# A change to a kernel

A Trainium2 kernel in raw Bass. Each change is traced through the code before it is run; then its result is given, and at the end why.

## The inputs

From the reference program:

~~~python
kernel_name = 'mk_gnn_preln_d4_gnn_r16_1cbc2b'
~~~

The reference program's inputs, by name, type and shape:

~~~text
x: float32 [3125, 160]
src: int32 [103125]
dst: int32 [103125]
edge_attr_12: float32 [103125, 12]
edge_attr_16: float32 [103125, 16]
edge_attr_32: float32 [103125, 32]
edge_attr_4: float32 [103125, 4]
node_vec1: float32 [3125, 1]
L0_gnn_W_sc0: float32 [64, 64]
L0_gnn_W_sc1: float32 [32, 32]
L0_gnn_W_l1_0: float32 [64, 64]
L0_gnn_W_l1_1: float32 [32, 32]
L0_gnn_W_fc1: float32 [12, 100]
L0_gnn_W_fc2: float32 [100, 192]
L0_gnn_W_l2_0: float32 [96, 64]
L0_gnn_W_l2_1: float32 [96, 32]
L1_gnn_W1: float32 [64, 8, 64]
L1_gnn_W2: float32 [32, 8, 64]
L1_gnn_W3: float32 [64, 8, 32]
L1_gnn_W4: float32 [32, 8, 32]
L1_gnn_Wm: float32 [160, 160]
L1_gnn_bm: float32 [160]
L1_gnn_Wu: float32 [320, 160]
L1_gnn_bu: float32 [160]
L2_gnn_Wm_ss: float32 [64, 64]
L2_gnn_Wm_vv: float32 [32, 64]
L2_gnn_Wm_sv: float32 [64, 32]
L2_gnn_Wm_vs: float32 [32, 32]
L2_gnn_Lm_s: float32 [64, 64]
L2_gnn_Lm_v: float32 [32, 32]
L2_gnn_Wu_ss: float32 [64, 64, 64]
L2_gnn_Wu_vv: float32 [32, 32, 64]
L2_gnn_Wu_sv: float32 [64, 32, 32]
L2_gnn_Wu_vs: float32 [32, 64, 32]
L2_gnn_Lu_s: float32 [64, 64]
L2_gnn_Lu_v: float32 [32, 32]
L3_gnn_gamma_s: float32 [64]
L3_gnn_beta_s: float32 [64]
L3_gnn_gamma_v: float32 [32]
L3_gnn_Ws_src: float32 [64, 64]
L3_gnn_Wv_src: float32 [32, 32]
L3_gnn_Ws_dst: float32 [64, 64]
L3_gnn_Wv_dst: float32 [32, 32]
L3_gnn_W_rbf: float32 [16, 224]
L3_gnn_W_alpha: float32 [96, 64]
L3_gnn_alpha_dot: float32 [1, 4, 16]
L3_gnn_Ws_val: float32 [96, 64]
L3_gnn_Wv_val: float32 [128, 32]
L3_gnn_Wg: float32 [64, 32]
L3_gnn_w2_ss: float32 [64]
L3_gnn_w2_sv: float32 [64]
L3_gnn_w2_vs: float32 [32]
L3_gnn_w2_vv0: float32 [32]
L3_gnn_w2_vv1: float32 [32]
L3_gnn_Ws_vlin: float32 [96, 64]
L3_gnn_Wv_vlin: float32 [128, 32]
L3_gnn_Wps: float32 [64, 64]
L3_gnn_Wpv: float32 [32, 32]
~~~

## The kernel

This version passes the check below. Parts that the changes do not touch are left out, as marked.

~~~python
import itertools
from contextlib import ExitStack
import numpy as np
import concourse.bass as bass
from concourse import mybir
ALU = mybir.AluOpType
ACT = mybir.ActivationFunctionType
AX = mybir.AxisListType
F32 = mybir.dt.float32
F16 = mybir.dt.float16
I32 = mybir.dt.int32
U32 = mybir.dt.uint32
P = 128
N = 3125
E = 103125
D = 160
CS, CV = 64, 32
NB = -(-N // P)
# ... lines 19 to 32 left out
QUAD = 4
# ... lines 34 to 41 left out
WORDS_D = 36
PAIR = 2
PW = PAIR * WORDS_D
S_DST, S_LOC, S_E4, S_E32 = 0, 1, 2, 6
WORDS_S = 38
# ... lines 47 to 59 left out
class Steps:
    def __init__(self, eng, sem, per=0, base=0):
        self.eng, self.sem, self.per, self.base, self.turn, self.k = eng, sem, per, base, None, 0
    def begin(self, turn):
        self.turn, self.k = turn, 0
    def done(self, ins):
        ins.then_inc(self.sem, 1)
        self.k += 1
        return self.k
    def value(self, k):
        return self.base + k if self.turn is None else self.turn * self.per + (self.base + k)
    def after(self, k=None):
        self.eng.wait_ge(self.sem, self.value(self.k if k is None else k))
    def link(self, ins):
        self.done(ins)
        self.after()
    def end(self):
        assert self.turn is None or self.k == self.per, (self.k, self.per)
# ... lines 78 to 81 left out
def stage_setup(nc, A, K):
    with ExitStack() as ctx:
# ... lines 84 to 90 left out
        with nc.Block() as block:
# ... lines 92 to 100 left out
            def _(act):
                act.wait_ge(cleared, 1)
                n = 0
                for buf, words in ((K["rows_d"], WORDS_D), (K["rows_s"], WORDS_S)):
                    flat = buf.rearrange("(p r) w -> p (r w)", p=P)
# ... lines 106 to 128 left out
                v.done(nc.vector.tensor_scalar(K["ident"][:, :], K["iota_f"][:, 0:P], K["part_f"][:, 0:1], None, ALU.is_equal))
# ... lines 130 to 138 left out
def stage_sort(nc, A, K):
    with ExitStack() as ctx:
# ... lines 141 to 151 left out
        before = sb("before", [P, 4, BINS], F16)
# ... lines 153 to 175 left out
        with nc.Block() as block:
# ... lines 177 to 187 left out
            def _(dve):
# ... lines 189 to 194 left out
                flat = lambda t: t[:, :, :].rearrange("p c t -> p (c t)")
# ... lines 196 to 253 left out
        with ExitStack() as ctx2:
# ... lines 255 to 257 left out
            rows_built, hot, ranked, placed, pos_ready, pool_seen, sent = (
# ... lines 259 to 358 left out
    K = {
        "X": sb("x_nodes", [P, NB, D]), "z": sb("node_attr", [P, NB]), "ident": sb("ident", [P, P]),
        "iota_i": sb("iota_i", [P, 512], I32), "iota_f": sb("iota_f", [P, 512]), "iota_h": sb("iota_h", [P, 512], F16),
        "part_i": sb("part_i", [P, 1], I32), "part_f": sb("part_f", [P, 1]), "part1_f": sb("part1_f", [P, 1]),
        "slot_i": sb("slot_i", [P, 10], I32), "slot_f": sb("slot_f", [P, 10]),
        "lower_h": sb("lower_h", [P, P], F16), "ones_h": sb("ones_h", [P, P], F16), "slotsize_h": sb("slotsize_h", [1, P], F16),
# ... lines 365 to 375 left out
def stage_norm(nc, K, H, tag):
    with ExitStack() as ctx:
# ... lines 378 to 381 left out
        steps, var_ready, std_ready = sem("norm_steps"), sem("var_ready"), sem("std_ready")
# ... lines 383 to 431 left out
                    nc.tensor.transpose(turn[:, 0:P], hb[:, 0:P], K["ident"][:, :])
                    nc.tensor.transpose(turn[0:D - P, P:2 * P], hb[:, P:D], K["ident"][:, :]).then_inc(turned, 1)
# ... lines 434 to 444 left out
def stage_layer0(nc, A, K):
    SIN, COS = float(np.sin(np.pi / 8)), float(np.cos(np.pi / 8))
    RN, NEF = A["L0_gnn_W_fc1"].shape[1], A["L0_gnn_W_fc1"].shape[0]
    WN = 2 * CS + 2 * CV
    MS = CS + CV
    MW = 4 * MS
    QUADS = QUADS_D
    with ExitStack() as ctx:
# ... lines 453 to 456 left out
        bins = sb("bins", [1, 10 * P], I32)
        with ExitStack() as inner:
            sbi = lambda n, s, d=F32: inner.enter_context(nc.sbuf_tensor("l0_" + n, s, d))
# ... lines 460 to 516 left out
        pay = [sb(f"edge_rows{k}", [P, QUAD, WORDS_D]) for k in range(2)]
        xg = [sb(f"source_rows{k}", [P, QUAD, D]) for k in range(2)]
        pay_t, hid = sb("edge_rows_turned", [PW, QUAD // PAIR, P]), sb("hidden", [RN, QUAD * P])
# ... lines 520 to 523 left out
        hot = [sb(f"node_onehot{k}", [P, QUAD, P]) for k in range(2)]
        with ExitStack() as inner:
            ps = lambda n, s: inner.enter_context(nc.psum_tensor("l0_" + n, s, F32))
            semi = inner.enter_context(Semaphores(nc))
            p_turn, p_hid, p_w, p_sum = ps("p_turn", [P, 512]), ps("p_hid", [P, 512]), ps("p_w", [P, QUAD, 256]), ps("p_sum", [P, 2, 512])
            pay_in = [semi(f"pay_in{k}") for k in range(2)]
            xg_in = [semi(f"xg_in{k}") for k in range(2)]
            turned, turn_copied, hid_done, silu_done, w_done, msgs, summed, added, chain, pool_seen, pe_seen = (
                semi(n) for n in ("turned", "turn_copied", "hid_done", "silu_done", "w_done", "msgs", "summed", "added", "msg_steps", "pool_seen", "pe_seen"))
            ITERS = QUADS // 2
            with nc.Block() as block:
# ... lines 535 to 567 left out
                            ins = nc.tensor.transpose(p_turn[0:PW, h * P:(h + 1) * P], pay[k][:, PAIR * h:PAIR * (h + 1), :].rearrange("p s w -> p (s w)"), K["ident"][:, :])
# ... lines 569 to 591 left out
                def _(dve):
                    v = Steps(dve, chain, per=8)
                    bin_reg = dve.alloc_register("l0_bin")
                    def messages(q, k, loaded):
                        v.begin(q)
                        e0 = xg[k][:, :, 0:CS]
                        y0, y1 = pay[k][:, :, D_E4:D_E4 + 1], pay[k][:, :, D_E4 + 1:D_E4 + 4]
# ... lines 599 to 641 left out
        with ExitStack() as inner:
            sbi = lambda n, s, d=F32: inner.enter_context(nc.sbuf_tensor("l0_" + n, s, d))
            ps = lambda n, s: inner.enter_context(nc.psum_tensor("l0_" + n, s, F32))
            semi = inner.enter_context(Semaphores(nc))
# ... lines 646 to 662 left out
                            ins = nc.tensor.transpose(p_t[0:MS, j * P:(j + 1) * P], ab[:, j * MS:(j + 1) * MS], K["ident"][:, :])
# ... lines 664 to 722 left out
                    nc.tensor.transpose(turn[:, 0:P], hb[:, 0:P], K["ident"][:, :])
                    nc.tensor.transpose(turn[0:D - P, P:2 * P], hb[:, P:D], K["ident"][:, :]).then_inc(turned, 1)
# ... lines 725 to 753 left out
                        ins = nc.tensor.transpose(turn[:, col:col + rows], ub[j][:, :], K["ident"][0:rows, 0:rows])
# ... lines 755 to 763 left out
def stage_node_sums(nc, K, table, bins, acc1, acc2, edge_col, channels, products, counts, tag):
    CH = channels + 1
    ITERS = SLOTS_S // BATCH_S
    QB = BATCH_S // QUAD
    X2 = D + 1 - P
    X2_OUT = X2 if counts else CV
    with ExitStack() as ctx:
        sb = lambda n, s, d=F32: ctx.enter_context(nc.sbuf_tensor(tag + "_" + n, s, d))
        ps = lambda n, s: ctx.enter_context(nc.psum_tensor(tag + "_" + n, s, F32))
        sem = ctx.enter_context(Semaphores(nc))
        pay = [sb(f"edge_rows{q}", [P, QUAD, WORDS_S]) for q in range(QB)]
# ... lines 775 to 781 left out
        built, outer, evacuated, contracted, added, pool_seen, hot_done, pe_seen, sp_seen = (
            sem(n) for n in ("built", "outer", "evacuated", "contracted", "added", "pool_seen", "hot_done", "pe_seen", "sp_seen"))
        with nc.Block() as block:
            @block.sync
            def _(sp):
                with sp.Fori(0, ITERS + 1) as it:
                    for q in range(QB):
# ... lines 789 to 793 left out
                        sp.dma_start(pay[q][:, :, :], K["rows_s"][bass.ds(at, QUAD * P), :].rearrange("(s p) w -> p s w", p=P)).then_inc(pay_in[q], 16)
            @block.gpsimd
            def _(pool):
                with pool.Fori(0, ITERS + 1) as it:
                    for q in range(QB):
# ... lines 799 to 802 left out
                        for s in range(QUAD):
                            pool.indirect_dma_start(xg[q][:, s, :], None, table,
                                                    bass.IndirectOffsetOnAxis(ap=pay[q][:, s, S_DST:S_DST + 1].bitcast(U32), axis=0)).then_inc(xg_in[q], 16)
# ... lines 806 to 808 left out
            def _(dve):
                regs = [dve.alloc_register(f"s_bin{channels}_{s}") for s in range(BATCH_S)]
                def build(it, q):
                    dve.wait_ge(pay_in[q], it * 16 + 16)
                    dve.wait_ge(outer, it * BATCH_S + QUAD * (q + 1))
                    hot = eh[q][:, :, channels, :]
                    nc.vector.tensor_tensor(hot, free(K["iota_f"][:, 1:2], [0, QUAD], [1, G]),
                                            free(pay[q][:, 0, S_LOC:S_LOC + 1], [WORDS_S, QUAD], [0, G]), ALU.is_equal).then_inc(hot_done, 1)
                    dve.wait_ge(hot_done, it * QB + (q + 1))
                    nc.vector.tensor_tensor(eh[q][:, :, 0:channels, :],
                                            free(pay[q][:, 0, edge_col:edge_col + 1], [WORDS_S, QUAD], [1, channels], [0, G]),
                                            free(hot, [CH * G, QUAD], [0, channels], [1, G]), ALU.mult).then_inc(built, 1)
# ... lines 821 to 838 left out
            def _(pe):
                pe.sem_inc(outer, BATCH_S)
                with pe.Fori(0, ITERS) as it:
                    for q in range(QB):
                        pe.wait_ge(built, it * QB + (QB + q + 1))
                        pe.sem_inc(pe_seen, 1)
                        pe.wait_ge(xg_in[q], it * (16 * QUAD) + 16 * QUAD)
                        pe.sem_inc(pe_seen, 1)
# ... lines 847 to 853 left out
                    pe.sem_inc(pe_seen, 1)
                    pe.wait_ge(added, it * BATCH_S + 1)
                    pe.sem_inc(pe_seen, 1)
# ... lines 857 to 865 left out
            def _(act):
                act.sem_inc(evacuated, 2)
                with act.Fori(0, ITERS) as it:
                    for j in range(BATCH_S):
                        act.wait_ge(outer, it * BATCH_S + (BATCH_S + j + 1))
                        nc.scalar.copy(z1[:, :, j, :], p1[:, j % 2, 0:CH * G].rearrange("p (c n) -> p c n", n=G))
                        nc.scalar.copy(z2[:, :, j, :], p2[0:X2, j % 2, 0:CH * G].rearrange("p (c n) -> p c n", n=G)).then_inc(evacuated, 1)
def stage_layer1(nc, A, K):
    NS = 8
    R2, RT = 2.0 ** -0.5, 3.0 ** -0.5
    with ExitStack() as ctx:
# ... lines 877 to 887 left out
        with ExitStack() as inner:
            sbi = lambda n, s, d=F32: inner.enter_context(nc.sbuf_tensor("l1_" + n, s, d))
# ... lines 890 to 893 left out
            bins = sbi("bins", [1, 10 * P], I32)
# ... lines 895 to 957 left out
        with ExitStack() as inner:
            sbi = lambda n, s, d=F32: inner.enter_context(nc.sbuf_tensor("l1_" + n, s, d))
            ps = lambda n: inner.enter_context(nc.psum_tensor("l1_" + n, [P, 512], F32))
            semi = inner.enter_context(Semaphores(nc))
# ... lines 962 to 966 left out
            taken, agg, agg_copied, upd, upd_copied = (semi(n) for n in ("taken", "agg", "agg_copied", "upd", "upd_copied"))
            with nc.Block() as block:
# ... lines 969 to 994 left out
                def _(act):
                    act.sem_inc(upd_copied, 1)
                    with act.Fori(0, NP // NC_W) as c:
# ... lines 998 to 1000 left out
                        nc.scalar.copy(ag2[:, :], pa2[0:CV, 0:NC_W]).then_inc(agg_copied, 1)
                        act.wait_ge(upd, c + 2)
                        nc.scalar.activation(ut1[:, n], pu1[:, 0:NC_W], ACT.Identity, bias=bu1[:, 0:1])
                        nc.scalar.activation(ut2[:, n], pu2[0:CV, 0:NC_W], ACT.Identity, bias=bu2[:, 0:1]).then_inc(upd_copied, 1)
        stage_back(nc, K, H, [(ut1, P, 0), (ut2, CV, P)], "l1b")
def stage_layer2(nc, A, K):
    R3, R8, R32 = 3.0 ** -0.5, CS ** -0.5, CV ** -0.5
    with ExitStack() as ctx:
# ... lines 1009 to 1011 left out
        with ExitStack() as inner:
            sbi = lambda n, s, d=F32: inner.enter_context(nc.sbuf_tensor("l2_" + n, s, d))
# ... lines 1014 to 1020 left out
            bins = sbi("bins", [1, 10 * P], I32)
# ... lines 1022 to 1073 left out
        with ExitStack() as inner:
            sbi = lambda n, s, d=F32: inner.enter_context(nc.sbuf_tensor("l2_" + n, s, d))
            semi = inner.enter_context(Semaphores(nc))
# ... lines 1077 to 1086 left out
            w_in, w_steps = semi("w_in2"), semi("w_steps2")
# ... lines 1088 to 1090 left out
            steps = []
# ... lines 1092 to 1107 left out
            arrived = {g: semi(f"{g}_in") for g in loads}
            made, used, seen, upd, upd_copied = (semi(n) for n in ("made", "used", "seen", "upd", "upd_copied"))
            with nc.Block() as block:
                @block.scalar
                def _(act):
# ... lines 1113 to 1124 left out
                    with act.Fori(0, NB) as t:
                        act.wait_ge(upd, t + 1)
                        nc.scalar.copy(U[:, bass.ds(t, 1), :].rearrange("p o f -> p (o f)"), p_u[:, 0:D]).then_inc(upd_copied, 1)
                @block.sync
                def _(sp):
# ... lines 1130 to 1134 left out
                    def free_to_load(group, t):
                        sp.wait_ge(made, t * STEPS + last_use[group])
                        sp.sem_inc(seen, 1)
                    with sp.Fori(0, NB) as t:
# ... lines 1139 to 1141 left out
                        sp.sem_inc(seen, 1)
# ... lines 1143 to 1184 left out
                def _(pe):
                    pe.sem_inc(used, STEPS)
                    with pe.Fori(0, NB) as t:
                        pe.wait_ge(upd_copied, t + 1)
                        pe.sem_inc(seen, 1)
                        pe.wait_ge(made, t * STEPS + (STEPS + 1))
                        pe.sem_inc(seen, 1)
                        pe.wait_ge(arrived["lin"], t * 32 + 32)
                        pe.sem_inc(seen, 1)
# ... lines 1194 to 1199 left out
                        for m, (_, _, _, weights, cols) in enumerate(steps):
                            pe.wait_ge(made, t * STEPS + (STEPS + m + 1))
                            pe.sem_inc(seen, 1)
# ... lines 1203 to 1214 left out
HEADS, AS, AV = 4, 16, 8
HW = AS + 3 * AV + 1
NEVER = 1e30
def stage_equivariant_norm(nc, K, H, S, gs, bs, gv):
    with ExitStack() as ctx:
# ... lines 1220 to 1223 left out
        steps, squares_ready, roots_ready = sem("norm_steps"), sem("squares_ready"), sem("roots_ready")
# ... lines 1225 to 1228 left out
        with nc.Block() as block:
# ... lines 1230 to 1252 left out
            def _(act):
                act.wait_ge(squares_ready, 1)
                nc.scalar.activation(var[:, :], var[:, :], ACT.Sqrt, bias=eps[:, 0:1], scale=1.0 / CS)
                nc.scalar.activation(rms[:, :], rms[:, :], ACT.Sqrt, bias=eps[:, 0:1], scale=1.0 / CV).then_inc(roots_ready, 1)
def stage_layer3(nc, A, K):
    W3 = lambda n: A["L3_gnn_" + n]
    PAIRS = SLOTS_D // PAIR
    TURN = 4
    TURNS = -(-(PAIRS + 3) // TURN) * TURN
    MS, FW, WN = CS + CV, 4 * P, 2 * CS + 3 * CV
    LEAD = 3 * PAIR
    with ExitStack() as ctx:
# ... lines 1265 to 1268 left out
        w_rbf = sb("w_rbf", [PW, PAIR, WN])
# ... lines 1270 to 1272 left out
        bins = sb("bins", [1, LEAD + 10 * P], I32)
        sel, apart = sb("sel", [3 * HEADS, HEADS, P], BF16), sb("apart", [P, P], BF16)
        wp1, wp2 = sb("wp1", [P, D]), sb("wp2", [CV, D])
        ident_b = sb("ident_b", [P, P], BF16)
        tab_d = sb("table_dst", [P, NB, D])
        with ExitStack() as inner:
            sbi = lambda n, s, d=F32: inner.enter_context(nc.sbuf_tensor("l3_" + n, s, d))
# ... lines 1280 to 1291 left out
            with nc.Block() as block:
# ... lines 1293 to 1323 left out
                def _(dve):
# ... lines 1325 to 1328 left out
                    nc.vector.memset(w_rbf[:, :, :], 0.0).then_inc(w_clear, 1)
# ... lines 1330 to 1333 left out
                    v.done(nc.vector.tensor_copy(ident_b[:, :], K["ident"][:, :]))
                    v.done(nc.vector.tensor_scalar(apart[:, :], K["ident"][:, :], 1.0, NEVER, ALU.subtract, ALU.mult))
# ... lines 1336 to 1353 left out
                def _(pe):
                    pe.wait_ge(w_loaded, 1)
                    nc.tensor.transpose(p_t[0:CS, 0:MS], w_a[0:MS, CS:2 * CS], K["ident"][0:MS, 0:MS]).then_inc(w_turned, 1)
# ... lines 1357 to 1359 left out
                def _(act):
                    act.wait_ge(w_turned, 1)
                    nc.scalar.copy(val_t[:, :], p_t[0:CS, 0:MS]).then_inc(w_copied, 1)
# ... lines 1363 to 1371 left out
        acc, top = sb("sums", [P, NB, HEADS, HW]), sb("maxima", [P, NB, HEADS])
        with ExitStack() as inner:
            sbi = lambda n, s, d=F32: inner.enter_context(nc.sbuf_tensor("l3_" + n, s, d))
            ps = lambda n, s, d=F32: inner.enter_context(nc.psum_tensor("l3_" + n, s, d))
            semi = inner.enter_context(Semaphores(nc))
            four = lambda n, s, d=F32: [sbi(f"{n}{u}", s, d) for u in range(4)]
            two = lambda n, s, d=F32: [sbi(f"{n}{u}", s, d) for u in range(2)]
            pay, xg = four("edge_rows", [P, PAIR, WORDS_D]), four("source_rows", [P, PAIR, D])
            hot = four("node_onehot", [P, PAIR, P])
            hot_t, hot_tb = four("onehot_turned", [P, PAIR * P]), four("onehot_turned_b", [P, PAIR * P], BF16)
            pay_t = sbi("edge_rows_turned", [PW, P])
            msg = sbi("message", [P, PAIR, D])
            us, uv = sbi("weighted_s", [P, PAIR, 2, CS]), sbi("weighted_v", [P, PAIR, 3, 3, CV])
            F, G_ = two("product1", [P, PAIR, 4, P]), two("product2", [P, PAIR, 4, P])
# ... lines 1386 to 1388 left out
            th, sg, val_v = sbi("half_tanh", [P, PAIR, MS]), sbi("twice_sigmoid", [P, PAIR, MS]), sbi("val_v", [P, PAIR, 3, CV])
            slope, leaky, lsum = sbi("slope", [P, PAIR, CS]), sbi("leaky", [P, PAIR, CS]), sbi("logits", [P, PAIR, HEADS])
            none = sbi("empty_row", [P, PAIR])
            logit = two("logits_kept", [P, PAIR, HEADS])
            rest = sbi("rest", [P, PAIR, 2, HEADS])
            a3, a3_t = sbi("logit_parts", [P, PAIR, 3, HEADS], BF16), sbi("logit_parts_turned", [3 * HEADS, PAIR * P], BF16)
            qm, mn, drop, shrink = (sbi(n, [P, HEADS]) for n in ("pair_max", "new_max", "max_step", "shrink"))
            ea, Z = sbi("weight_logits", [P, PAIR, HEADS]), sbi("weighted", [P, PAIR, HEADS, HW])
            p_f = ps("p_front", [P, 512])
            p_a3 = p_f[0:3 * HEADS, 3 * P:4 * P].bitcast(BF16)
            p_w, p_d = ps("p_weights", [P, PAIR, 256]), ps("p_dst", [P, 512])
            p_t = [ps(f"p_turn{u}", [P, 512]) for u in range(2)]
            p_a, p_h, p_m = ps("p_logits_values", [P, PAIR, 256]), ps("p_heads", [P, 512]), ps("p_max", [P, 2, PAIR * P])
            heads = lambda s: p_h[:, s * D:(s + 1) * D].rearrange("p (h c) -> p h c", h=HEADS)
# ... lines 1403 to 1419 stand in the diff
                def _(sp):
                    sp.wait_ge(m["cleared"], 1)
                    def load(it, u):
                        for n in rows_readers:
                            sp.wait_ge(m[n], value(n, it, u, -3))
                            sp.sem_inc(m["sp_seen"], 1)
                        r = (it * TURN + u) * (PAIR * P)
                        sp.dma_start(pay[u][:, :, :], K["rows_d"][bass.ds(r, PAIR * P), :].rearrange("(s p) w -> p s w", p=P)).then_inc(pay_in[u], 16)
                    with sp.Fori(0, TURNS // TURN) as it:
                        for u in range(TURN):
                            load(it, u)
                    load(TURNS // TURN, 0)
                @block.gpsimd
                def _(pool):
                    TT = nc.gpsimd.tensor_tensor
                    def wait(n, v):
                        pool.wait_ge(m[n], v)
                        pool.sem_inc(m["pool_seen"], 1)
                    def gather(u, loaded):
                        pool.wait_ge(pay_in[u], loaded)
                        pool.sem_inc(m["pool_seen"], 1)
                        for s in range(PAIR):
                            pool.indirect_dma_start(xg[u][:, s, :], None, K["table0"],
                                                    bass.IndirectOffsetOnAxis(ap=pay[u][:, s, D_SRC:D_SRC + 1].bitcast(U32), axis=0)).then_inc(xg_in[u], 16)
                    def cross(v, n, w, pay_, out, done):
                        y1 = lambda i, *d: free(pay_[:, 0, D_E4 + 1 + i:D_E4 + 2 + i], [WORDS_D, PAIR], *d)
                        there, back = crossed[n], crossed_back[n]
                        v.done(TT(there[:, :, 0:2, :], w(1, 2), y1(2, [1, 2], [0, CV]), ALU.mult))
                        v.done(TT(there[:, :, 2, :], w(0, 1)[:, :, 0, :], y1(1, [0, CV]), ALU.mult))
                        v.done(TT(back[:, :, 0, :], w(2, 1)[:, :, 0, :], y1(1, [0, CV]), ALU.mult))
                        v.done(TT(back[:, :, 1:3, :], w(0, 2), y1(2, [1, 2], [0, CV]), ALU.mult))
                        v.after()
# ... lines 1452 to 1454 left out
                    v = Steps(pool, m["pool_steps"], per=TURN * 13)
                    with pool.Fori(0, TURNS // TURN) as it:
                        v.begin(it)
                        for u in range(TURN):
                            t = lambda n, off=0, k=None: value(n, it, u, off, k)
                            prev = (u - 1) % 4
                            gather((u + 1) % 4, it * 16 + 16 * ((u + 1) // 4 + 1))
                            wait("uv_made", t("uv_made"))
                            cross(v, 0, lambda i, n: uv[:, :, i:i + n, 2, :], pay[u], F[u % 2], "a_crossed")
                            lk = logit[prev % 2]
                            wait("lsum_made", t("lsum_made"))
                            v.done(TT(lk[:, :, :], lsum[:, :, :], free(none[:, :], [1, PAIR], [0, HEADS]), ALU.add))
                            wait("a3_turned", t("a3_turned"))
                            v.after()
                            pool.sem_inc(m["pool_seen"], 1)
                            v.link(nc.gpsimd.tensor_copy(a3[:, :, 0, :], lk[:, :, :]))
                            v.link(TT(rest[:, :, 0, :], lk[:, :, :], a3[:, :, 0, :], ALU.subtract))
                            pool.sem_inc(m["pool_seen"], 1)
                            v.link(nc.gpsimd.tensor_copy(a3[:, :, 1, :], rest[:, :, 0, :]))
                            v.link(TT(rest[:, :, 1, :], rest[:, :, 0, :], a3[:, :, 1, :], ALU.subtract))
                            pool.sem_inc(m["pool_seen"], 1)
                            nc.gpsimd.tensor_copy(a3[:, :, 2, :], rest[:, :, 1, :]).then_inc(m["a3_made"], 1)
                            wait("val_made", t("val_made"))
                            cross(v, 1, lambda i, n: val_v[:, :, i:i + n, :], pay[prev], G_[prev % 2], "b_crossed")
                        v.end()
                    pool.wait_ge(xg_in[0], (TURNS // TURN + 1) * 16 * PAIR)
# ... lines 1481 to 1524 stand in the diff
                            for s in range(PAIR):
# ... lines 1526 to 1533 stand in the diff
                                nc.tensor.matmul(p_a[:, s, 0:D], f_t[s][:, 0:P], w_a[:, :], start=True, stop=True)
                                for i in range(3):
                                    ins = nc.tensor.matmul(p_a[:, s, D + CV * i:D + CV * (i + 1)], f_t[s][:, (i + 1) * P:(i + 2) * P], w_v[:, :], start=True, stop=True)
                            ins.then_inc(m["logits_done"], 1)
                            for n in ("b_done", "b_scaled", "b_crossed"):
                                wait(n, -1)
                            for s in range(PAIR):
# ... lines 1541 to 1546 stand in the diff
                                split = lambda w, n: w.rearrange("p (h c) -> p h c", c=n)
                                nc.tensor.matmul(heads(s)[:, :, 0:AS], g_t[s][:, 0:P], split(w_hs[:, :], AS), start=True, stop=True)
                                for i in range(3):
                                    ins = nc.tensor.matmul(heads(s)[:, :, AS + AV * i:AS + AV * (i + 1)], g_t[s][:, (i + 1) * P:(i + 2) * P], split(w_hv[:, :], AV), start=True, stop=True)
                            ins.then_inc(m["heads_done"], 1)
                            wait("max_made")
# ... lines 1553 to 1575 stand in the diff
                                nc.scalar.copy(f_t[s][:, :], p_t[s][:, :]).then_inc(m["f_copied"], 1)
                            wait("logits_done")
                            wait("b_done", -1)
                            nc.scalar.activation(slope[:, :, :], p_a[:, :, 0:CS], ACT.Copy, scale=0.2)
                            nc.scalar.activation(th[:, :, :], p_a[:, :, CS:D], ACT.Tanh, scale=0.5).then_inc(m["tanh_done"], 1)
                            wait("heads_done", -1)
# ... lines 1582 to 1587 stand in the diff
                            wait("summed")
                            nc.scalar.activation(Z[:, :, :, HW - 1], ea[:, :, :], ACT.Exp).then_inc(m["ex_done"], 1)
                            wait("us_made")
                            for s in range(PAIR):
# ... lines 1592 to 1601 stand in the diff
                    v = Steps(dve, m["steps"])
# ... lines 1603 to 1608 stand in the diff
                        dve.sem_inc(m[n], c)
                    dve.sem_inc(m["cleared"], 1)
                    bin_c, bin_e = dve.alloc_register("l3_bin_c"), dve.alloc_register("l3_bin_e")
                    TT = nc.vector.tensor_tensor
                    y0 = lambda q, *d: free(pay[q][:, 0, D_E4:D_E4 + 1], [WORDS_D, PAIR], *d)
                    y1 = lambda q, *d: free(pay[q][:, 0, D_E4 + 1:D_E4 + 2], [WORDS_D, PAIR], *d)
                    parts = lambda out, c, n: free(out[:, 0, 1, c:c + 1], [PT, PAIR], [P, 3], [1, n])
                    def onehot(u, loaded):
                        dve.wait_ge(pay_in[u], loaded)
# ... lines 1618 to 1624 stand in the diff
                            def wait(n, off=0, k=None):
                                dve.wait_ge(m[n], value(n, it, u, off, k))
                            prev = (u - 1) % 4
                            dve.reg_load([bin_e], bins[0:1, bass.ds((it * TURN + u) * PAIR, 1)])
                            dve.reg_load([bin_c], bins[0:1, bass.ds((it * TURN + u) * PAIR + PAIR, 1)])
# ... lines 1630 to 1641 stand in the diff
                            w.after(shrunk)
                            TT(acc_b, acc_b, p_h[:, SUM:SUM + HEADS * HW].rearrange("p (h c) -> p h c", h=HEADS), ALU.add).then_inc(m["acc_done"], 1)
                            wait("f_turned", -1)
                            wait("a_scaled", -1)
                            wait("a_crossed", -1)
                            w.after(msg_made)
                            TT(us[:, :, :, :], p_w[:, :, 0:2 * CS].rearrange("p s (a c) -> p s a c", a=2), free(msg[:, :, 0:1], [D, PAIR], [0, 2], [1, CS]), ALU.mult).then_inc(m["us_made"], 1)
                            for i in range(3):
# ... lines 1650 to 1656 stand in the diff
                            f = F[u % 2]
                            w.done(TT(f[:, :, 0, 0:CS], us[:, :, 0, :], y0(u, [0, CS]), ALU.mult))
                            wait("max_taken")
                            mn_made = w.done(TT(mn[:, :], top_b, qm[:, :], ALU.max))
                            w.done(TT(parts(f, CS, CV), uv[:, :, :, 0, :], y0(u, [0, 3], [0, CV]), ALU.mult))
                            w.after(dots_made)
                            dots_made = w.done(TT(dots[:, :, 0, :], dots[:, :, 0, :], dots[:, :, 1, :], ALU.add))
                            w.after(mn_made)
                            dropped = w.done(TT(drop[:, :], top_b, mn[:, :], ALU.subtract))
                            onehot((u + 1) % 4, it * 16 + 16 * ((u + 1) // 4 + 1))
                            w.after(dots_made)
                            TT(f[:, :, 0, CS:MS], dots[:, :, 0, :], dots[:, :, 2, :], ALU.add).then_inc(m["a_done"], 1)
                            w.after(dropped)
                            dve.sem_inc(m["dve_seen"], 1)
# ... lines 1671 to 1683 stand in the diff
                            nc.vector.tensor_reduce(lsum[:, :, :], leaky[:, :, :].rearrange("p s (h c) -> p s h c", h=HEADS), AX.X, ALU.add).then_inc(m["lsum_made"], 1)
                            wait("max_gathered")
                            wait("ex_done", -1)
                            TT(ea[:, :, :], logit[u % 2][:, :, :], p_h[:, MG:SUM].rearrange("p (s h) -> p s h", s=PAIR), ALU.subtract).then_inc(m["ea_made"], 1)
                            g = G_[prev % 2]
                            wait("g_turned", -1)
                            wait("val_made")
                            dots_made = w.done(TT(dots[:, :, :, :], val_v[:, :, :, :], y1(prev, [1, 3], [0, CV]), ALU.mult))
                            w.done(TT(g[:, :, 0, 0:CS], sg[:, :, 0:CS], y0(prev, [0, CS]), ALU.mult))
                            w.after(dots_made)
                            dots_made = w.done(TT(dots[:, :, 0, :], dots[:, :, 0, :], dots[:, :, 1, :], ALU.add))
                            w.done(TT(parts(g, CS, CV), val_v[:, :, :, :], y0(prev, [0, 3], [0, CV]), ALU.mult))
                            w.after(dots_made)
                            TT(g[:, :, 0, CS:MS], dots[:, :, 0, :], dots[:, :, 2, :], ALU.add).then_inc(m["b_done"], 1)
                            wait("ex_done")
                            wait("heads_done")
                            for s, done in ((0, "rows_used"), (1, "z_made")):
                                TT(Z[:, s, :, 0:HW - 1], heads(s), free(Z[:, s, 0, HW - 1:HW], [HW, HEADS], [0, HW - 1]), ALU.mult).then_inc(m[done], 1)
                        w.end()
        with ExitStack() as inner:
            sbi = lambda n, s, d=F32: inner.enter_context(nc.sbuf_tensor("l3_" + n, s, d))
            semi = inner.enter_context(Semaphores(nc))
            den, agg, upd = sbi("weight_sums", [P, NB, HEADS]), sbi("head_means", [P, NB, D]), sbi("update", [P, NB, D])
            steps, x_done = semi("steps"), semi("x_done")
            with nc.Block() as block:
                @block.vector
                def _(dve):
                    v = Steps(dve, steps)
                    v.link(nc.vector.tensor_scalar(den[:, :, :], acc[:, :, :, HW - 1], 1e-16, None, ALU.add))
# ... lines 1713 to 1729 left out
        K = consts(nc, ctx, A)
# ... lines 1731 to 1742 left out
    for name, value in inputs.items():
# ... lines 1744 to 1750 left out
~~~

## The check

Each version is built for the chip and then run in the instruction-level simulator with its race detector on. The run must end, and the outputs must be finite and agree with the reference within bounds. A version can fail by a data race, a semaphore race, a deadlock, NaN or inf, wrong values, a read of memory that it has not written, or a refusal by the build. The simulator fills memory that was never written with NaN and refuses most reads of bytes that still belong to an earlier tile.

## Change 1, to the kernel above

~~~diff
--- before.py
+++ after.py
@@ -1403,17 +1403,18 @@
             MG, SUM = 2 * D, 2 * D + PAIR * HEADS
             pay_in = [semi(f"pay_in{u}") for u in range(4)]
             xg_in = [semi(f"xg_in{u}") for u in range(4)]
-            once = ("hot_made", "front_turned", "front_copied", "front_done", "us_made", "uv_made", "a_done", "a_scaled", "a_crossed",
+            ahead = ("hot_made", "front_turned", "front_copied", "front_done")
+            once = ("us_made", "uv_made", "a_done", "a_scaled", "a_crossed",
                     "logits_done", "tanh_done", "lsum_made", "a3_made", "a3_turned", "a3_copied", "heads_done", "max_made", "max_gathered",
-                    "shrink_done", "ea_made", "ex_done", "val_made", "b_done", "z_made", "summed", "acc_done")
+                    "shrink_done", "ea_made", "ex_done", "sg_made", "val_made", "b_done", "z_made", "summed", "acc_done")
             twice = ("f_turned", "f_copied", "g_turned", "g_copied", "masked", "max_taken")
             rows_readers = ("rows_used", "b_scaled", "b_crossed")
             plain = ("cleared", "steps", "pool_steps", "pe_seen", "pool_seen", "sp_seen", "dve_seen")
-            m = {n: semi(n) for n in once + twice + rows_readers + plain}
+            m = {n: semi(n) for n in ahead + once + twice + rows_readers + plain}
             credit = {n: 1 for n in once} | {n: 2 for n in twice} | {n: 3 for n in rows_readers}
             def value(name, it, u, off=0, k=None):
                 per = 2 if name in twice else 1
-                return it * (TURN * per) + ((u + off) * per + (per if k is None else k) + credit[name])
+                return it * (TURN * per) + ((u + off) * per + (per if k is None else k) + credit.get(name, 1))
             PT = 4 * P
             with nc.Block() as block:
                 @block.sync
@@ -1481,44 +1482,38 @@
                 @block.tensor
                 def _(pe):
                     bin_reg = pe.alloc_register("l3_pe_bin")
+                    flat = lambda tile: tile.rearrange("p s w -> p (s w)")
+                    def seen(n, v):
+                        pe.wait_ge(m[n], v)
+                        pe.sem_inc(m["pe_seen"], 1)
+                    def front_turn(u):
+                        for s in range(PAIR):
+                            nc.tensor.transpose(p_f[:, s * P:(s + 1) * P], hot[u][:, s, :], K["ident"][:, :])
+                        nc.tensor.transpose(p_f[0:PW, 2 * P:3 * P], flat(pay[u][:, :, :]), K["ident"][:, :]).then_inc(m["front_turned"], 1)
+                    def front(u, b):
+                        for s in range(PAIR):
+                            nc.tensor.matmul(p_w[:, s, 0:WN], pay_t[:, :], w_rbf[:, s, :], start=True, stop=True)
+                        for s in range(PAIR):
+                            ins = nc.tensor.matmul(p_d[:, s * D:(s + 1) * D], hot_t[u][:, s * P:(s + 1) * P], tab_d[:, bass.ds(b, 1), :].rearrange("p o f -> p (o f)"), start=True, stop=True)
+                        ins.then_inc(m["front_done"], 1)
+                    def bin_of(slot):
+                        pe.reg_load([bin_reg], bins[0:1, bass.ds(slot + LEAD, 1)])
+                        return pe.snap(bin_reg, min_val=0, max_val=NB - 1)
+                    def masked(half, u):
+                        for j in range(2):
+                            nc.tensor.matmul(p_m[:, j, :], sel[:, 2 * half + j, :], a3_t[:, :], start=True, stop=False)
+                            ins = nc.tensor.matmul(p_m[:, j, :], apart[:, :], hot_tb[u][:, :], start=False, stop=True)
+                        ins.then_inc(m["masked"], 1)
                     pe.wait_ge(m["cleared"], 1)
+                    seen("hot_made", 1)
+                    front_turn(0)
+                    seen("front_copied", 1)
+                    front(0, bin_of(0))
                     with pe.Fori(0, TURNS // TURN) as it:
                         for u in range(TURN):
-                            def wait(n, off=0, k=None):
-                                pe.wait_ge(m[n], value(n, it, u, off, k))
-                                pe.sem_inc(m["pe_seen"], 1)
-                            prev, prev2, prev3 = (u - 1) % 4, (u - 2) % 4, (u - 3) % 4
-                            wait("hot_made")
-                            wait("a3_copied", -1)
-                            for s in range(PAIR):
-                                nc.tensor.transpose(p_f[:, s * P:(s + 1) * P], hot[u][:, s, :], K["ident"][:, :])
-                            nc.tensor.transpose(p_f[0:PW, 2 * P:3 * P], pay[u][:, :, :].rearrange("p s w -> p (s w)"), K["ident"][:, :]).then_inc(m["front_turned"], 1)
-                            wait("front_copied")
-                            wait("uv_made", -1)
-                            pe.reg_load([bin_reg], bins[0:1, bass.ds((it * TURN + u) * PAIR + LEAD, 1)])
-                            b = pe.snap(bin_reg, min_val=0, max_val=NB - 1)
-                            for s in range(PAIR):
-                                nc.tensor.matmul(p_w[:, s, 0:WN], pay_t[:, :], w_rbf[:, s, :], start=True, stop=True)
-                            for s in range(PAIR):
-                                ins = nc.tensor.matmul(p_d[:, s * D:(s + 1) * D], hot_t[u][:, s * P:(s + 1) * P], tab_d[:, bass.ds(b, 1), :].rearrange("p o f -> p (o f)"), start=True, stop=True)
-                            ins.then_inc(m["front_done"], 1)
-                            wait("a3_made", -1)
-                            for s in range(PAIR):
-                                ins = nc.tensor.transpose(p_a3[:, s * P:(s + 1) * P], a3[:, s, :, :].rearrange("p k h -> p (k h)"), ident_b[:, :])
-                            ins.then_inc(m["a3_turned"], 1)
-                            def masked(half):
-                                for j in range(2):
-                                    nc.tensor.matmul(p_m[:, j, :], sel[:, 2 * half + j, :], a3_t[:, :], start=True, stop=False)
-                                    ins = nc.tensor.matmul(p_m[:, j, :], apart[:, :], hot_tb[prev2][:, :], start=False, stop=True)
-                                ins.then_inc(m["masked"], 1)
-                            wait("a3_copied")
-                            wait("max_taken", -1)
-                            masked(0)
-                            wait("z_made", -1)
-                            wait("acc_done", -1)
-                            for s in range(PAIR):
-                                ins = nc.tensor.matmul(p_h[:, SUM:SUM + HEADS * HW], hot[prev3][:, s, :], Z[:, s, :, :].rearrange("p h c -> p (h c)"), start=s == 0, stop=s == PAIR - 1)
-                            ins.then_inc(m["summed"], 1)
+                            wait = lambda n, off=0, k=None: seen(n, value(n, it, u, off, k))
+                            ahead_u, prev, prev2, prev3 = (u + 1) % 4, (u - 1) % 4, (u - 2) % 4, (u - 3) % 4
+                            b = bin_of((it * TURN + u + 1) * PAIR)
                             for n in ("a_done", "a_scaled", "a_crossed"):
                                 wait(n, -1)
                             wait("g_copied", -1)
@@ -1526,8 +1521,13 @@
                                 for c in range(4):
                                     ins = nc.tensor.transpose(p_t[s][:, c * P:(c + 1) * P], F[prev % 2][:, s, c, :], K["ident"][:, :])
                                 ins.then_inc(m["f_turned"], 1)
+                            wait("z_made", -1)
+                            wait("acc_done", -1)
+                            for s in range(PAIR):
+                                ins = nc.tensor.matmul(p_h[:, SUM:SUM + HEADS * HW], hot[prev3][:, s, :], Z[:, s, :, :].rearrange("p h c -> p (h c)"), start=s == 0, stop=s == PAIR - 1)
+                            ins.then_inc(m["summed"], 1)
                             wait("max_taken", 0, 1)
-                            masked(1)
+                            masked(1, prev2)
                             wait("val_made", -1)
                             for s in range(PAIR):
                                 wait("f_copied", 0, s + 1)
@@ -1541,6 +1541,9 @@
                                 for c in range(4):
                                     ins = nc.tensor.transpose(p_t[s][:, c * P:(c + 1) * P], G_[prev2 % 2][:, s, c, :], K["ident"][:, :])
                                 ins.then_inc(m["g_turned"], 1)
+                            wait("a3_copied", -1)
+                            wait("hot_made")
+                            front_turn(ahead_u)
                             wait("acc_done")
                             for s in range(PAIR):
                                 wait("g_copied", 0, s + 1)
@@ -1553,23 +1556,31 @@
                             for s in range(PAIR):
                                 ins = nc.tensor.matmul(p_h[:, MG + s * HEADS:MG + (s + 1) * HEADS], hot_t[prev2][:, s * P:(s + 1) * P], mn[:, :], start=True, stop=True)
                             ins.then_inc(m["max_gathered"], 1)
+                            wait("front_copied")
+                            wait("uv_made")
+                            front(ahead_u, b)
+                            wait("a3_made")
+                            for s in range(PAIR):
+                                ins = nc.tensor.transpose(p_a3[:, s * P:(s + 1) * P], a3[:, s, :, :].rearrange("p k h -> p (k h)"), ident_b[:, :])
+                            ins.then_inc(m["a3_turned"], 1)
+                            wait("a3_copied")
+                            wait("max_taken")
+                            masked(0, prev)
                 @block.scalar
                 def _(act):
+                    def front(u):
+                        nc.scalar.copy(hot_t[u][:, :], p_f[:, 0:2 * P])
+                        nc.scalar.copy(hot_tb[u][:, :], p_f[:, 0:2 * P])
+                        nc.scalar.copy(pay_t[:, :], p_f[0:PW, 2 * P:3 * P]).then_inc(m["front_copied"], 1)
                     act.wait_ge(m["cleared"], 1)
+                    act.wait_ge(m["front_turned"], 1)
+                    front(0)
                     with act.Fori(0, TURNS // TURN) as it:
                         for u in range(TURN):
                             def wait(n, off=0, k=None):
                                 act.wait_ge(m[n], value(n, it, u, off, k))
                             prev = (u - 1) % 4
                             y1 = lambda q, s, i: pay[q][:, s, D_E4 + 1 + i:D_E4 + 2 + i]
-                            wait("front_turned")
-                            wait("front_done", -1)
-                            nc.scalar.copy(hot_t[u][:, :], p_f[:, 0:2 * P])
-                            nc.scalar.copy(hot_tb[u][:, :], p_f[:, 0:2 * P])
-                            nc.scalar.copy(pay_t[:, :], p_f[0:PW, 2 * P:3 * P]).then_inc(m["front_copied"], 1)
-                            wait("a3_turned")
-                            wait("masked", -1)
-                            nc.scalar.copy(a3_t[:, :], p_a3).then_inc(m["a3_copied"], 1)
                             wait("logits_done", -1)
                             for s in range(PAIR):
                                 wait("f_turned", 0, s + 1)
@@ -1582,6 +1593,9 @@
                             for s in range(PAIR):
                                 wait("g_turned", 0, s + 1)
                                 nc.scalar.copy(g_t[s][:, :], p_t[s][:, :]).then_inc(m["g_copied"], 1)
+                            wait("front_turned")
+                            wait("front_done", -1)
+                            front((u + 1) % 4)
                             wait("max_made")
                             nc.scalar.activation(shrink[:, :], drop[:, :], ACT.Exp).then_inc(m["shrink_done"], 1)
                             wait("ea_made")
@@ -1592,10 +1606,13 @@
                                 for i in range(3):
                                     ins = nc.scalar.activation(F[u % 2][:, s, 1 + i, 0:CS], us[:, s, 1, :], ACT.Copy, scale=y1(u, s, i))
                             ins.then_inc(m["a_scaled"], 1)
-                            wait("tanh_done")
+                            wait("a3_turned")
+                            wait("masked", 0, 1)
+                            nc.scalar.copy(a3_t[:, :], p_a3).then_inc(m["a3_copied"], 1)
+                            wait("sg_made")
                             for s in range(PAIR):
                                 for i in range(3):
-                                    ins = nc.scalar.activation(G_[prev % 2][:, s, 1 + i, 0:CS], th[:, s, 0:CS], ACT.Identity, scale=y1(prev, s, i), bias=y1(prev, s, i))
+                                    ins = nc.scalar.activation(G_[prev % 2][:, s, 1 + i, 0:CS], sg[:, s, 0:CS], ACT.Copy, scale=y1(prev, s, i))
                             ins.then_inc(m["b_scaled"], 1)
                 @block.vector
                 def _(dve):
@@ -1603,6 +1620,7 @@
                     for group in (pay, xg, hot, hot_t, hot_tb, F, G_, logit, (a3, Z, acc, shrink, mn, ea, drop)):
                         for tile in group:
                             nc.vector.memset(tile[...], 0.0)
+                    nc.vector.memset(p_m[:, :, :], -NEVER)
                     v.done(nc.vector.memset(top[:, :, :], -NEVER))
                     v.after()
                     for n, c in credit.items():
@@ -1618,7 +1636,7 @@
                         TT(hot[u][:, :, :], free(K["iota_f"][:, 1:2], [0, PAIR], [1, P]),
                            free(pay[u][:, 0, D_LOC:D_LOC + 1], [WORDS_D, PAIR], [0, P]), ALU.is_equal).then_inc(m["hot_made"], 1)
                     onehot(0, 16)
-                    w = Steps(dve, m["steps"], per=TURN * 16, base=v.k)
+                    w = Steps(dve, m["steps"], per=TURN * 15, base=v.k)
                     with dve.Fori(0, TURNS // TURN) as it:
                         w.begin(it)
                         for u in range(TURN):
@@ -1630,12 +1648,12 @@
                             be, bc = dve.snap(bin_e, min_val=0, max_val=NB - 1), dve.snap(bin_c, min_val=0, max_val=NB - 1)
                             acc_b = acc[:, bass.ds(be, 1), :, :].rearrange("p o h c -> p (o h) c")
                             top_b = top[:, bass.ds(bc, 1), :].rearrange("p o h -> p (o h)")
-                            wait("masked", 0, 1)
+                            wait("masked", -1, 2)
                             nc.vector.tensor_reduce(qm[:, 0:2], p_m[:, :, :], AX.X, ALU.max).then_inc(m["max_taken"], 1)
                             wait("shrink_done", -1)
                             wait("acc_done", -1)
                             shrunk = w.done(TT(acc_b, acc_b, free(shrink[:, :], [1, HEADS], [0, HW]), ALU.mult))
-                            wait("front_done")
+                            wait("front_done", -1)
                             dve.wait_ge(xg_in[u], it * (16 * PAIR) + 16 * PAIR)
                             msg_made = w.done(TT(msg[:, :, :], p_d[:, 0:2 * D].rearrange("p (s f) -> p s f", s=PAIR), xg[u][:, :, :], ALU.add))
                             wait("summed")
@@ -1650,7 +1668,7 @@
                                 ins = TT(uv[:, :, i, :, :], p_w[:, :, 2 * CS:WN].rearrange("p s (a c) -> p s a c", a=3),
                                          free(msg[:, 0, CS + CV * i:CS + CV * i + 1], [D, PAIR], [0, 3], [1, CV]), ALU.mult)
                             ins.then_inc(m["uv_made"], 1)
-                            wait("masked", 0, 2)
+                            wait("masked", 0, 1)
                             nc.vector.tensor_reduce(qm[:, 2:4], p_m[:, :, :], AX.X, ALU.max).then_inc(m["max_taken"], 1)
                             wait("uv_made")
                             dots_made = w.done(TT(dots[:, :, :, :], uv[:, :, :, 1, :], y1(u, [1, 3], [0, CV]), ALU.mult))
@@ -1671,13 +1689,14 @@
                             nc.vector.tensor_copy(top_b, mn[:, :]).then_inc(m["max_made"], 1)
                             wait("tanh_done")
                             leaky_made = w.done(TT(leaky[:, :, :], p_a[:, :, 0:CS], slope[:, :, :], ALU.max))
-                            sg_made = w.done(nc.vector.tensor_scalar(sg[:, :, :], th[:, :, :], 1.0, None, ALU.add))
+                            wait("b_scaled", -1)
+                            nc.vector.tensor_scalar(sg[:, :, :], th[:, :, :], 1.0, None, ALU.add).then_inc(m["sg_made"], 1)
                             wait("a3_made", -1)
                             w.done(nc.vector.tensor_scalar(none[:, :], pay[prev][:, :, D_LOC], 0.5, -NEVER, ALU.is_lt, ALU.mult))
                             w.after(leaky_made)
                             leaky_made = w.done(TT(leaky[:, :, :], leaky[:, :, :], free(alpha_dot[:, :], [0, PAIR], [1, CS]), ALU.mult))
                             wait("b_crossed", -1)
-                            w.after(sg_made)
+                            wait("sg_made")
                             TT(val_v[:, :, :, :], free(sg[:, 0, CS:CS + 1], [MS, PAIR], [0, 3], [1, CV]),
                                p_a[:, :, D:256].rearrange("p s (i c) -> p s i c", i=3), ALU.mult).then_inc(m["val_made"], 1)
                             w.after(leaky_made)
~~~

### Trace

1. The diff, hunk by hunk.
 - Names: `hot_made`, `front_turned`, `front_copied` and `front_done` move to `ahead`, which gets no credit. `sg_made` is new in `once`. `value` uses `credit.get(name, 1)`.
 - PE head: helpers, a prologue `front_turn(0)` / `front(0, bin_of(0))`, and removal of the in-turn front, a3 turn, `masked(0)` and `summed` blocks (`p_f`, `p_w`, `p_d`, `p_m`, `p_h`, `p_a3`).
 - PE middle: `summed` goes after the F transposes, `masked(1, prev2)` takes an argument, and `front_turn(ahead_u)` follows the G transposes.
 - PE tail: `front(ahead_u, b)`, the a3 transposes under `wait("a3_made")`, and `masked(0, prev)`.
 - ACT: front copies move ahead by one turn, the `a3_t` copy moves late, and the G_ scaling reads `sg` instead of `th`.
 - DVE: `p_m` memset, 15 steps per turn instead of 16, moved waits on `masked` and `front_done`, and `sg_made` as a semaphore.
 - Pool: no hunk touches its body.

2. Do the ahead counts fit? Let T = it*4+u. `value` gives T+2 at offset 0. The prologue leaves `hot_made`, `front_turned`, `front_copied` and `front_done` at 1 each, and turn T raises each to T+2. At T=0, 1 and 7 PE waits for `hot_made` at 2, 3 and 9, which `onehot((u + 1) % 4, ...)` in the same DVE turn supplies. DVE's `wait("front_done", -1)` needs T+1, the front built one turn earlier. These counts fit.

3. May ACT's `front((u + 1) % 4)` overwrite live tiles? `pay_t` is freed by `wait("front_done", -1)`. `hot_t` and `hot_tb` of slot T+1 last held T-3. Their last readers are the gather matmul and `masked(1, prev2)` of PE turn T-1, both issued before `front_turn` of turn T. The Trainium skill's TensorE page states that matmuls complete in program order, so `front_turned` covers those reads.

4. `p_w` and `p_d` are rewritten by `front(ahead_u, b)` late in turn T. `wait("uv_made")` needs T+2, and DVE raises it after the reads for `msg`, `us` and `uv`. The WAR closes there. In `p_f`, `front_turn(ahead_u)` follows `wait("a3_copied", -1)`, and the later `p_a3` transposes follow `wait("front_copied")`, so the front copies have left the bank.

5. `masked` starts at credit 2. Turn T adds half 1 (2T+3), then half 0 (2T+4). DVE's first wait is `wait("masked", -1, 2)`, worth 2T+2: 2 at T=0, 4 at T=1, 16 at T=7. Its second is 2T+3. PE waits for `max_taken` at 2T+3 before half 1 and 2T+4 before half 0. At T=0 the first half comes from the new `p_m` memset, 2 x 256 fp32 = 2 KiB, a legal fp32 VectorE write. The counts agree.

6. DVE step count: `w.done` calls fell by one, since `sg` now increments `sg_made`, and `per` fell from 16 to 15. ACT reads `sg` after `wait("sg_made")`. DVE rewrites `sg` only after `wait("b_scaled", -1)`. Its own read of `sg` for `val_v` one turn earlier stands before later semaphore-linked work. The arithmetic holds too: `th*y + y` equals `sg*y` for `sg = th+1`.

7. Who writes `a3_t` before `masked(1, prev2)` at T=0? Formerly `wait("a3_copied")` before `masked(0)` made ACT fill it from the zeroed `a3`. Now PE reaches `masked(1, 2)` after `max_taken` >= 3, while ACT's copy comes later in the turn behind `wait("masked", 0, 1)`. The memset list names `a3`, `Z`, `acc` and others, but not `a3_t`. No printed line writes it earlier, so the read takes whatever those bytes hold: NaN if nothing ever wrote them, leftovers if an earlier stage used the space. This stays open as a fault; which of the two holds depends on addresses that cannot be totalled here.

8. Does the a3 hand-over with Pool still advance? Pool's unchanged lines are `wait("a3_turned", t("a3_turned"))`, then the three writes of `a3`, the last with `.then_inc(m["a3_made"], 1)`. Here `t("a3_turned")` has offset 0, so the value is T+1 plus credit 1, which is T+2. In the old PE the transposes followed `wait("a3_made", -1)`, worth T+1, so PE turned last turn's parts first and Pool then overwrote them. The new PE has:
 `wait("a3_made")` at T+2, then the transposes with `.then_inc(m["a3_turned"], 1)`.

9. Run T=0. Credits: `a3_made` = 1, `a3_turned` = 1. Pool passes `lsum_made` once DVE produces it and then waits for `a3_turned` >= 2. The only increments are the credit and the PE block. PE gets through `max_gathered`, `front_copied` >= 2 and `uv_made` >= 2, then waits for `a3_made` >= 2. The only increment beyond the credit is Pool's, which stands behind its own wait. Each waits for the other.

10. Can another queue break the circle? ACT issues its front copy, shrink, exp and A scaling, then stops at `wait("a3_turned")` >= 2. DVE finishes turn 0 as far as `b_done`, because `wait("a3_made", -1)` needs only 1 and the credit supplies it. In turn 1 its first wait is `masked` >= 4, which needs `masked(0, prev)` behind the blocked PE wait. No queue supplies either count. No middle or last trip is reached.

11. Remaining places. `b = bin_of((it * TURN + u + 1) * PAIR)` reads two entries further than before on the final trip; the lines that fill `bins` and set `SLOTS_D` are left out. PE snaps it at the top of the turn and uses it in `front` with no rewrite of `bin_reg` between. The reordered `summed` still waits for `z_made` and `acc_done` of T-1, and DVE's `summed` wait does not depend on the late blocks.

12. Weighing. Two faults stand in turn 0. The `a3_t` read is issued earlier, but how it shows depends on what lies under the tile, and finite leftovers may pass without a stop. The circle `a3_turned` -> `a3_made` -> `a3_turned` closes on every schedule, from constants that are printed. The forecast is that the run never leaves the first turn of the layer 3 loop and ends as a deadlock. The next most likely outcome is a complaint about the unwritten `a3_t`.

Verdict before the run: it deadlocks (chance of passing: 3 in 100).

### Result

The version read memory that it had not written, or went out of bounds.

~~~text
RuntimeError: Attempt to read data for sbuf tensor l3_logit_parts_turned (id: 305) accessed memory that's potentially conflicting with
  - l2_outer7 (line 1075, 
~~~

## Trying a fix

Step 7: `l3_logit_parts_turned` (id 305) is `a3_t`, whose bytes still belong to `l2_outer7`; the message is cut there. A zero memset before `cleared` restores the former start. Steps 8 to 10's circle must open too: Pool needs the previous turn's `a3_turned`.

~~~diff
--- before.py
+++ after.py
@@ -1466,5 +1466,5 @@
                             wait("lsum_made", t("lsum_made"))
                             v.done(TT(lk[:, :, :], lsum[:, :, :], free(none[:, :], [1, PAIR], [0, HEADS]), ALU.add))
-                            wait("a3_turned", t("a3_turned"))
+                            wait("a3_turned", t("a3_turned", -1))
                             v.after()
                             pool.sem_inc(m["pool_seen"], 1)
@@ -1618,5 +1618,5 @@
                 def _(dve):
                     v = Steps(dve, m["steps"])
-                    for group in (pay, xg, hot, hot_t, hot_tb, F, G_, logit, (a3, Z, acc, shrink, mn, ea, drop)):
+                    for group in (pay, xg, hot, hot_t, hot_tb, F, G_, logit, (a3, a3_t, Z, acc, shrink, mn, ea, drop)):
                         for tile in group:
                             nc.vector.memset(tile[...], 0.0)
~~~

The memset precedes `cleared`, so `masked(1, prev2)` at T=0 reads zeros. Pool now waits for T+1, which the credit supplies at T=0 and the transposes of turn T-1 later; PE then gets `a3_made` at T+2. `a3` is still rewritten only after its transposes. The remaining risk is a fault in left-out lines, such as the `bins` entries read two slots further; the printed counts close on every later turn. Chance of passing: 86 in 100.

The patched version passed the check.

The run confirms that the two hunks together pass; neither ran alone, so the circle rests on the printed counts, and the patched version was not run on a chip. Both cure: the zeros define the first read, and the -1 opens the circle, giving up no part of the change. "restores the former start" holds for `a3_t` alone: turn 0's `qm[:, 0:2]` now starts from -NEVER in `p_m`.

## Why change 1 failed

The rule that most reads of bytes of an earlier tile are refused comes from the check. Before the change, `wait("a3_copied")` stood before both halves, so ACT's copy of the zeroed `a3` filled `a3_t` first. On a chip the read would take leftovers into `qm` and `mn`. Finite ones may be harmless and NaN could spread through `hot_t` times `mn`, which the print does not settle.

The second fault's rule: two queues whose waits each need the other's next increment never move. PE's old `wait("a3_made", -1)` had the credit to start on. The hang of the new waits was not run, since the run stopped at the read.

The trace in hindsight. Step 12 went wrong, not the reading of the code. It weakened step 7's fault with "finite leftovers may pass without a stop", though the check itself says that most reads of an earlier tile's bytes are refused and unwritten bytes are NaN. No address total was needed, since either case fails.

Step 12 ranked the deadlock first because it is certain, but the read is as certain and comes sooner. In PE's turn, `masked(1, prev2)` is issued before the G transposes, `front(ahead_u, b)` and `wait("a3_made")`, where the circle closes. The circle of steps 8 to 10 does follow from the printed counts; the patched version does not have it.

Step 6 left the `sg` overwrite loosely closed: `wait("val_made")` closes it for the read into `val_v`, and the last `w.after(dots_made)` of the turn closes it for the read of `sg` into `g`, which the step did not name.

To carry over. When a pipeline change moves a consumer ahead of its producer in the loop, check that the carried tile is written before the consumer's first read, not only that its semaphores have credit. When two faults are certain, find from the order on each queue which one the run reaches first before ranking them.
